# A change to a kernel

A Trainium2 kernel in raw Bass. Each change is traced through the code before it is run; then its result is given, and at the end why.

## The inputs

The reference program's inputs, by name, type and shape:

~~~text
x: float32 [128, 64, 128]
ctx_1024: float32 [128, 64, 128]
L0_ffn_gate_w: float32 [8, 128]
L0_ffn_w1: float32 [8, 128, 128]
L0_ffn_b1: float32 [8, 128]
L0_ffn_w2: float32 [8, 128, 128]
L0_ffn_b2: float32 [8, 128]
L0_ffn_w3: float32 [8, 128, 128]
L0_ffn_b3: float32 [8, 128]
L0_ffn_sw1: float32 [256, 128]
L0_ffn_sw2: float32 [256, 128]
L0_ffn_sw3: float32 [128, 256]
L1_xattn_Wq: float32 [128, 128]
L1_xattn_bq: float32 [128]
L1_xattn_qk_b: float32 [128]
L1_xattn_Wv: float32 [128, 128]
L1_xattn_bv: float32 [128]
L1_ffn_clip_x: float32 [1]
L1_ffn_clip_down: float32 [1]
L1_ffn_w_gate: float32 [352, 128]
L1_ffn_w_up: float32 [352, 128]
L1_ffn_w_down: float32 [128, 352]
~~~

## The kernel

This version passes the check below. Parts that the changes do not touch are left out, as marked.

~~~python
from contextlib import ExitStack
import concourse.bass as bass
from concourse import mybir
fp32 = mybir.dt.float32
fp32r = mybir.dt.float32r
bf16 = mybir.dt.bfloat16
i32 = mybir.dt.int32
ALU = mybir.AluOpType
ACT = mybir.ActivationFunctionType
AX = mybir.AxisListType
RMAX = bass.bass_isa.ReduceOp.max
P = 128
TOK = 8192
SEQ = 64
CH = 512
TPC = CH // P
NCH = TOK // CH
NT = TOK // P
EARLY = NT - 2 * TPC
E = 8
NB_FFN = 3
I_FFN = 352
EPS = 1e-5
QMAX = 127.0
MAGIC = 12582912.0
SPLIT = (0, 1, 2, 3, 4, 5, 6, 7)
WHOLE = tuple(e for e in range(E) if e not in SPLIT)
W1, W3, SW1, SW2, W2 = 0, 8, 16, 18, 20
NW = W2 + len(SPLIT)
SW3, W2_WHOLE = 0, 2
NF = W2_WHOLE + len(WHOLE)
SCORE_SCALE = (P / 16) ** -0.5
def build(nc, x, ctxT, wall, wfull, biases, b3rep, b3pick, gateT, wqT, wvT, wgu, wd, clips, ident, causal, down8, out):
    x_v = x.rearrange("(t p) d -> p t d", p=P)
    out_v = out.rearrange("(t p) d -> p t d", p=P)
    weight_dram = nc.dram_tensor("weight_by_tile", (NT * E, P), fp32).ap()
    mask_dram = nc.dram_tensor("mask_by_tile", (NT * E, P), bf16).ap()
    with ExitStack() as ctx:
        def sb(name, shape, dt=fp32):
            return ctx.enter_context(nc.sbuf_tensor(name, shape, dt))
        def sem(name):
            return ctx.enter_context(nc.semaphore(name))
        def tile4(ap):
            return ap.rearrange("p (t n) -> p t n", t=TPC)
        X = sb("X", [P, TOK])
# ... lines 46 to 73 left out
        gg = sb("gg", [P, 2, CH])
        work = sb("work", [P, 5 * CH])
        ga, zz, yy, yf = (work[:, i * CH:(i + 1) * CH] for i in range(4))
        b3a, b3b, b3c = (gg[0:24, 0, i * P:(i + 1) * P] for i in range(3))
        b3h = gg[0:24, 0, 3 * P:3 * P + P // 2].bitcast(bf16)
        wgu_all = gg[:, :, :].rearrange("p b n -> p (b n)")[:, 0:2 * NB_FFN * P]
# ... lines 80 to 87 left out
        HT = NT // 2
        GW = HT * E
# ... lines 90 to 103 left out
        mk = sb("mk", [P, 2 * CH], bf16)
        b3s = sb("b3s", [P, E, P], bf16)
        pick = sb("pick", [24, 3 + E])
        bias = sb("bias", [P, 19])
        bqk = sb("bqk", [P, 1])
# ... lines 109 to 127 left out
        nb_a = sb("nb_a", [P, 2, TPC])
        mv = [None, None] + [sb(f"mv{i}", [P, NT, 2]) for i in (2, 3)]
        sd = [None, None] + [sb(f"sd{i}", [P, NT]) for i in (2, 3)]
        rs = [None, None] + [sb(f"rs{i}", [P, NT]) for i in (2, 3)]
        mx = sb("mx", [P, TPC])
        rsum = sb("rsum", [P, TPC])
# ... lines 134 to 140 left out
        bank = [ctx.enter_context(nc.psum_tensor(f"bank{i}", [P, CH], fp32)) for i in range(8)]
# ... lines 142 to 157 left out
        LOADS = [(0, 1), (1, 1), (2, 1), (3, 1), (4, 4), (8, 8)]
        x_dma = [sem(f"x_dma{i}") for i in range(len(LOADS))]
        c_dma = [sem(f"c_dma{i}") for i in range(len(LOADS))]
        names = """consts weights_dma small_dma landed tables pool_consts act_consts
            amax_done wscale_done wgu_rounded wd_rounded diag_done wprep_pe wprep_done bqk_done b3_step b3_ready
            stat1_done stats1 sqrt1 recip1 xn_done base_done ctx_copied s_done sm_done o_done x1_done stat2_done stats2
            sqrt2 recip2 n2_done t2_done n2_copied n2_stored logits_done wh_done wl_done
            route shifted exp_g expclip routed route_t tr_copied
            weight_stored mask_stored
# ... lines 167 to 174 left out
        S = {n: sem(n) for n in names}
        def has(c, lag=0):
            return not isinstance(c, int) or 0 <= c - lag < NCH
        def skewed(engine, slot, lag):
            for c in range(lag):
                slot(c)
            with engine.Fori(lag, NCH) as c:
                slot(c)
            for c in range(NCH, NCH + lag):
                slot(c)
        def paired(engine, slot, lag, head=8, peeled=0, first=0):
            for c in range(first, head):
                slot(c, c % 2)
            with engine.Fori(head // 2, (NCH - peeled) // 2) as j:
                slot(2 * j, 0)
                slot(2 * j + 1, 1)
            for c in range(NCH - peeled, NCH + lag):
                slot(c, c % 2)
        def wait(engine, name, value):
            if not isinstance(value, int) or value > 0:
                engine.wait_ge(S[name], value)
        block = ctx.enter_context(nc.Block())
        @block.sync
        def _(sp):
            def load(i):
                c0, n = LOADS[i]
                sp.dma_start(X[:, c0 * CH:(c0 + n) * CH].rearrange("p (t d) -> p t d", d=P),
                             x_v[:, c0 * TPC:(c0 + n) * TPC, :]).then_inc(x_dma[i], 16)
                if i >= 2:
                    sp.dma_start(ctx_t[:, c0 * CH:(c0 + n) * CH], ctxT[:, c0 * CH:(c0 + n) * CH]).then_inc(c_dma[i], 16)
            def arrived(i):
                sp.wait_ge(x_dma[i], 16)
                sp.wait_ge(c_dma[i], 16)
                sp.sem_inc(S["landed"], LOADS[i][1])
# ... lines 209 to 219 left out
            arrived(3)
            small = ((bias[:, :], biases), (d8[:, :], down8), (b3a, b3rep), (pick[:, :], b3pick), (clip[:, :], clips.partition_broadcast(P)))
            for dst, src in small:
                sp.dma_start(dst, src).then_inc(S["small_dma"], 16)
# ... lines 224 to 228 left out
            def store_routes(half):
                sp.wait_ge(S["tr_copied"], half + 1)
                rows = slice(half * GW, (half + 1) * GW)
                for dram, tr, stored in ((weight_dram, g_tr, "weight_stored"), (mask_dram, g_mtr, "mask_stored")):
                    sp.dma_start(dram[rows, :].rearrange("(g p) k -> p g k", p=P), tr.rearrange("p (g k) -> p g k", k=P))\
                        .then_inc(S[stored], 16)
                sp.wait_ge(S["weight_stored"], 16 * (half + 1))
                sp.wait_ge(S["mask_stored"], 16 * (half + 1))
# ... lines 237 to 239 left out
            def broadcast(c, half):
                src = w_v[bass.ds(c, 1), :, half * 512:half * 512 + 512]
                src = src.rearrange("c t n -> (c t) n").partition_broadcast(P)
                sp.dma_start(wb[:, half, :, :], src).then_inc(S[f"wb_dma{half}"], 16)
            def masks(c):
                for part in range(3):
                    dst = mk[part * E:(part + 1) * E, bass.ds((c % 2) * CH, CH)].rearrange("e (t k) -> e t k", t=TPC)
                    src = k_v[bass.ds(c, 1), :, :, :].rearrange("c e t k -> (c e) t k")
                    sp.dma_start(dst, src).then_inc(S["mk_dma"], 16)
# ... lines 249 to 257 left out
            def hold(name, value):
                sp.wait_ge(S[name], value)
                sp.sem_inc(S["sp_held"], 1)
            def next_chunk(c):
                hold("xs_done", E * c - 4)
                broadcast(c, 0)
                hold("xs_done", E * c)
                broadcast(c, 1)
# ... lines 266 to 283 left out
        def _(pe):
# ... lines 285 to 288 left out
            def stage_a(c, p):
# ... lines 290 to 304 left out
                if has(c, 5):
                    wait(pe, "n2_done", c - 4)
                    wait(pe, "n2_stored", c - 6)
                    for t in range(TPC):
                        cols = slice(t * P, (t + 1) * P)
                        last = nc.tensor.transpose(t2_bank[1 - p][:, cols], n2[:, 1 - p, cols], id32[:, :])
                    last.then_inc(S["t2_done"], 1)
                if has(c, 6):
                    wait(pe, "n2_copied", c - 5)
                    for t in range(TPC):
                        half = 1 if isinstance(c, int) and c - 6 >= NCH // 2 else 0
                        col = ((c - 6 - half * NCH // 2) * TPC + t) * E
                        last = mm(logits_bank[half][:, bass.ds(col, E)], n2_now[:, p, t * P:(t + 1) * P],
                                  gate_w[:, :], start=True, stop=True)
                    last.then_inc(S["logits_done"], 1)
                if isinstance(c, int) and c == 18:
                    transpose_routes(0)
            def transpose_routes(half):
                pe.wait_ge(S["routed"], half + 1)
                for g in range(2):
                    cols = slice(g * P, (g + 1) * P)
                    nc.tensor.transpose(tr_bank[half][:, cols], g_a[:, cols], id32[:, :])
                    last = nc.tensor.transpose(mtr_bank[half][:, cols], g_mask[:, cols], id16[:, :])
                last.then_inc(S["route_t"], 1)
            paired(pe, stage_a, 6, peeled=2)
            def mm3(out, w, hi, lo, start=True, stop=True):
                mm(out, wh[:, w, :], hi, start=start, stop=False)
                mm(out, wh[:, w, :], lo, start=False, stop=False)
                return mm(out, wl[:, w, :], hi, start=False, stop=stop)
            def shared_block(c, i):
                mm3(bank[6][:, :], SW1 + i, nh[:, :], nl[:, :])
                mm3(bank[7][:, :], SW2 + i, nh[:, :], nl[:, :]).then_inc(S["ab_done"], 1)
            def stage_b(c, e):
                n = E * c + e
                here = has(c)
                if here and e == 0:
                    wait(pe, "nh_done", c + 1)
                    wait(pe, "nl_done", c + 1)
                    wait(pe, "zz_done", c)
                    wait(pe, "x2_done", c)
                    wait(pe, "mk_dma", 48 * (c + 1))
                    if isinstance(c, int) and c == 1:
                        wait(pe, "tr_copied", 2)
                    shared_block(c, 0)
                if here:
                    wait(pe, "xh_done", n + 1)
                    wait(pe, "xl_done", n + 1)
                    wait(pe, "silu_done", n - 1)
                    if (e - 2) % E in SPLIT:
                        wait(pe, "hh_done", split_count(c if e >= 2 else c - 1, (e - 2) % E))
                    mm3(p1_bank[e % 2], W1 + e, xh[:, e % 4, :], xl[:, e % 4, :]).then_inc(S["p1_done"], 1)
                    wait(pe, "m3_done", n - 1)
                    mm3(p3_bank[e % 2], W3 + e, xh[:, e % 4, :], xl[:, e % 4, :], stop=False)
                    mm(p3_bank[e % 2], b3s[:, e, :], mk[:, bass.ds((c % 2) * CH, CH)], start=False, stop=True)\
                        .then_inc(S["p3_done"], 1)
                k = (e - 3) % E
                if step_exists(c, e, 3):
                    wait(pe, "prod_done", n - 4)
                    if k in SPLIT:
                        wait(pe, "hh_done", split_count(c if e >= 3 else c - 1, k))
                        wait(pe, "hl_done", split_count(c if e >= 3 else c - 1, k))
                        mm3(p2_bank[k % 2], W2 + SPLIT.index(k), hh[:, k % 4, :], hl[:, k % 2, :])\
                            .then_inc(S["p2_done"], 1)
                    else:
                        wait(pe, "silu_done", n - 2)
                        mm(p2_bank[k % 2], wf[:, W2_WHOLE + WHOLE.index(k), :], hid_b[:, k % 4, :], start=True, stop=True)\
                            .then_inc(S["p2_done"], 1)
                if here and e == 2:
                    wait(pe, "ga_done", 2 * c + 1)
                    wait(pe, "g_done", 2 * c + 1)
                    shared_block(c, 1)
                if isinstance(c, int) and (c, e) == (0, 6):
                    wait(pe, "g_done", 2)
                    transpose_routes(1)
                if here and e == 5:
                    wait(pe, "g_done", 2 * c + 2)
                    wait(pe, "ga_done", 2 * c + 2)
                    for i in range(2):
                        last = mm(bank[6][:, :], wf[:, SW3 + i, :], gg[:, i, :], start=i == 0, stop=i == 1)
                    last.then_inc(S["z_done"], 1)
                if isinstance(c, int) and (c, e) == (NCH, 4):
                    wait(pe, "c_weights", 32)
                    wait(pe, "m3_done", E * NCH)
                    wait(pe, "prod_done", E * NCH)
                    stage_c(0, 0)
                if e == 6 and has(c, 1):
                    wait(pe, "acc_done", E * c)
                    wait(pe, "g_done", 2 * c + 2 if here else 2 * NCH)
                    for t in range(TPC):
                        cols = slice(t * P, (t + 1) * P)
                        last = nc.tensor.transpose(bank[7][:, cols], yf[:, cols], id32[:, :])
                    last.then_inc(S["yt_done"], 1)
            pe.wait_ge(S["wh_done"], 1)
            pe.wait_ge(S["wl_done"], 2)
            pe.wait_ge(S["b3_ready"], 1)
            pe.wait_ge(S["shifted"], 2)
            pe.wait_ge(S["tr_copied"], 1)
            def stage_c(c, p):
                if has(c):
                    wait(pe, "n3_done", c + 1)
                    wait(pe, "n3t_done", c)
                    for t in range(TPC):
                        cols = slice(t * P, (t + 1) * P)
                        last = nc.tensor.transpose(bank[0][:, cols], n3[:, p, cols], id32[:, :])
                    last.then_inc(S["t3_done"], 1)
                    wait(pe, "vt_done", c)
                    mm(bank[1][:, :], wv[:, :], ctx_t[:, bass.ts(c, CH)], start=True, stop=True).then_inc(S["vt_pe"], 1)
                if has(c, 2):
                    wait(pe, "probs_done", c - 1)
                    wait(pe, "pt_done", c - 2)
                    for t in range(TPC):
                        last = nc.tensor.transpose(bank[4][:, t * P:(t + 1) * P], pr[p][:, t, :], id32[:, :])
                    last.then_inc(S["pt_pe"], 1)
                if has(c):
                    wait(pe, "n3t_done", c + 1)
                    wait(pe, "qt_done", c)
                    mm(bank[2][:, :], wq[:, :], n3_t[:, p, :], start=True, stop=True).then_inc(S["qt_pe"], 1)
                if has(c, 1):
                    wait(pe, "vt_done", c)
                    wait(pe, "v_done", c - 1)
                    for t in range(TPC):
                        cols = slice(t * P, (t + 1) * P)
                        last = nc.tensor.transpose(bank[3][:, cols], v_t[:, 1 - p, cols], id32[:, :])
                    last.then_inc(S["v_pe"], 1)
                if has(c, 2):
                    wait(pe, "pt_done", c - 1)
                    wait(pe, "v_done", c - 1)
                    wait(pe, "x3_done", c - 2)
                    for t in range(TPC):
                        cols = slice(t * P, (t + 1) * P)
                        last = mm(bank[6][:, cols], pr_t[:, p, cols], v_tok[:, p, cols], start=True, stop=True)
                    last.then_inc(S["o3_pe"], 1)
                if has(c):
                    wait(pe, "qt_done", c + 1)
                    wait(pe, "vt_done", c + 1)
                    wait(pe, "sub_done", c - 1)
                    if isinstance(c, int) and c == 1:
                        wait(pe, "x2_done", NCH + 1)
                    for t in range(TPC):
                        for half in range(2):
                            cols = slice(t * P + half * SEQ, t * P + half * SEQ + SEQ)
                            last = mm(sc_bank[p][half * SEQ:(half + 1) * SEQ, t * SEQ:(t + 1) * SEQ], q_t[:, p, cols],
                                      v_t[:, p, cols], start=True, stop=True)
                    last.then_inc(S["sc_pe"], 1)
# ... lines 449 to 482 left out
            def stage_d2(c, p):
                wait(pe, "hq_dve", c + 1)
                wait(pe, "hq_act", c + 1)
                wait(pe, "scaled_done", c - 1)
                for t in range(TPC):
                    for b in range(NB_FFN):
                        last = mm(down_bank[p][:, t * P:(t + 1) * P], hq[:, p, b * CH + t * P:b * CH + (t + 1) * P],
                                  wdq[:, b * P:(b + 1) * P], start=b == 0, stop=b == NB_FFN - 1)
                last.then_inc(S["down_done"], 1)
            paired(pe, stage_d2, 0, head=2)
        @block.scalar
        def _(act):
            A = nc.scalar.activation
            for i in range(2):
                cols = slice(LOADS[i][0] * CH, (LOADS[i][0] + LOADS[i][1]) * CH)
                act.dma_start(ctx_t[:, cols], ctxT[:, cols]).then_inc(c_dma[i], 16)
            act.wait_ge(S["act_consts"], 1)
            def load_table(function):
                A(table_out[:, :], eps_t[:, :], function).then_inc(S["tables"], 1)
            load_table(ACT.Sqrt)
            def stage_a(c, p):
                if has(c, 1):
                    wait(act, "aggr1_done", c)
                    wait(act, "recip1", c - 2)
                    A(sd_a[:, 0, 1 - p, :], mv_a[:, 0, 1 - p, :, 1], ACT.Sqrt, bias=eps_t[:, :]).then_inc(S["sqrt1"], 1)
                if has(c):
                    wait(act, "landed", c + 1)
                    wait(act, "s_done", c - 1)
                    A(ctx_now[:, p, :], ctx_t[:, bass.ts(c, CH)], ACT.Copy).then_inc(S["ctx_copied"], 1)
                if has(c, 4):
                    wait(act, "aggr2_done", c - 3)
                    wait(act, "recip2", c - 5)
                    A(sd_a[:, 1, p, :], mv_a[:, 1, p, :, 1], ACT.Sqrt, bias=eps_t[:, :]).then_inc(S["sqrt2"], 1)
                if has(c, 6):
                    wait(act, "t2_done", c - 5)
                    wait(act, "logits_done", c - 7)
                    A(n2_now[:, p, :], t2_bank[p], ACT.Copy).then_inc(S["n2_copied"], 1)
                    A(n2_t[:, bass.ts(c - 6, CH)], t2_bank[p], ACT.Copy).then_inc(S["n2_stored"], 1)
                if has(c, 1):
                    wait(act, "nb1_done", c)
                    wait(act, "o_done", c - 2)
                    wait(act, "base_done", c - 2)
                    for t in range(TPC):
                        last = A(xn[:, 1 - p, t * P:(t + 1) * P], X[:, bass.ds(((c - 1) * TPC + t) * P, P)], ACT.Identity,
                                 scale=rs_a[:, 0, 1 - p, t:t + 1], bias=nb_a[:, 1 - p, t:t + 1])
                    last.then_inc(S["xn_done"], 1)
                if isinstance(c, int) and c == 14:
                    route_exp(0)
                if isinstance(c, int) and c in (16, 17):
                    act.wait_ge(S["weights_dma"], 48)
                    if c == 16:
                        A(wh[:, W2:NW, :], w2stage, ACT.Copy)
                    else:
                        A(wh[:, 0:W2, :], wstage, ACT.Copy).then_inc(S["wh_done"], 1)
                if isinstance(c, int) and c == 18:
                    copy_routes(0)
            def split_high(c):
                A(nh[:, :], n2_t[:, bass.ts(c, CH)], ACT.Copy).then_inc(S["nh_done"], 1)
            def route_exp(half):
                act.wait_ge(S["shifted"], half + 1)
                A(g_sc, g_a, ACT.Exp).then_inc(S["exp_g"], 1)
            def copy_routes(half):
                act.wait_ge(S["route_t"], half + 1)
                A(g_tr, tr_bank[half], ACT.Copy)
                A(g_mtr, mtr_bank[half], ACT.Copy).then_inc(S["tr_copied"], 1)
            paired(act, stage_a, 6, peeled=2)
            split_high(0)
            route_exp(1)
            act.wait_ge(S["small_dma"], 80)
            A(sig[:, :], clip[:, :], ACT.Exp, scale=-1.0).then_inc(S["expclip"], 1)
            load_table(ACT.Silu)
            def stage_b(c, e):
                n = E * c + e
                here = has(c)
                if isinstance(c, int) and (c, e) == (1, 1):
                    copy_routes(1)
                if here and e in (3, 6):
                    i = e // 3 - 1
                    wait(act, "ab_done", 2 * c + i + 1)
                    wait(act, "g_done", 2 * c + i)
                    A(ga, bank[6][:, :], ACT.Silu).then_inc(S["ga_done"], 1)
                if e == 1 and has(c, 1):
                    wait(act, "z_done", c)
                    wait(act, "zz_added", c - 1)
                    A(zz, bank[6][:, :], ACT.Copy).then_inc(S["zz_done"], 1)
                k = (e - 3) % E
                if step_exists(c, e, 3):
                    wait(act, "p1_done", n - 2)
                    wait(act, "hl_done", n - 4)
                    A(hid_b[:, k % 2, :], p1_bank[k % 2], ACT.Silu, bias=bias[:, k:k + 1]).then_inc(S["silu_done"], 1)
                    if k in SPLIT:
                        wait(act, "p2_done", n - 6)
                        A(hh[:, k % 4, :], p1_bank[k % 2], ACT.Silu, bias=bias[:, k:k + 1]).then_inc(S["hh_done"], 1)
                if here:
                    wait(act, "xs_done", n + 1)
                    wait(act, "p3_done", n - 3)
                    A(xh[:, e % 4, :], xs[:, e % 2, :], ACT.Copy).then_inc(S["xh_done"], 1)
                if step_exists(c, e, 3):
                    wait(act, "p3_done", n - 2)
                    wait(act, "prod_done", n - 6)
                    A(m3[:, k % 4, :], p3_bank[k % 2], ACT.Copy).then_inc(S["m3_done"], 1)
                if isinstance(c, int) and (c, e) == (NCH, 3):
                    sqrt3(0)
                if e == 6 and chunk_follows(c):
                    wait(act, "ab_done", 2 * (c + 1))
                    split_high(c + 1)
            def sqrt3(part):
                tiles = slice(0, EARLY) if part == 0 else slice(EARLY, NT)
                act.wait_ge(S["stats3"], NCH if part else NCH - 2)
                A(sd[2][:, tiles], mv[2][:, tiles, 1], ACT.Sqrt, bias=eps_t[:, :]).then_inc(S["sqrt3"], 1)
            steps(act, stage_b)
            act.wait_ge(S["bqk_done"], 1)
            act.wait_ge(S["pr_zero"], 1)
            def stage_c(c, p):
                if has(c):
                    wait(act, "t3_done", c + 1)
                    wait(act, "qt_pe", c - 1)
                    A(n3_t[:, p, :], bank[0][:, :], ACT.Copy).then_inc(S["n3t_done"], 1)
                    wait(act, "vt_pe", c + 1)
                    wait(act, "v_pe", c - 1)
                    wait(act, "sc_pe", c - 1)
                    A(v_t[:, p, :], bank[1][:, :], ACT.Identity, bias=bias[:, 18:19]).then_inc(S["vt_done"], 1)
                if has(c, 2):
                    wait(act, "pt_pe", c - 1)
                    wait(act, "o3_pe", c - 3)
                    A(pr_t[:, p, :], bank[4][:, :], ACT.Copy).then_inc(S["pt_done"], 1)
                if isinstance(c, int) and c == 1:
                    sqrt3(1)
                if has(c, 1):
                    wait(act, "sub_done", c)
                    wait(act, "pt_pe", c - 2)
                    for half in range(2):
                        rows = slice(half * SEQ, (half + 1) * SEQ)
                        A(pr[1 - p][rows, :, half * SEQ:(half + 1) * SEQ], sc[rows, 1 - p, :, :], ACT.Exp, scale=SCORE_SCALE)\
                            .then_inc(S["exp_done"], 1)
                if has(c):
                    wait(act, "qt_pe", c + 1)
                    A(q_t[:, p, :], bank[2][:, :], ACT.Identity, bias=bqk[:, :]).then_inc(S["qt_done"], 1)
                if has(c, 1):
                    wait(act, "v_pe", c)
                    wait(act, "o3_pe", c - 2)
                    A(v_tok[:, 1 - p, :], bank[3][:, :], ACT.Copy).then_inc(S["v_done"], 1)
# ... lines 625 to 652 left out
            def stage_d2(c, p):
                if has(c, 2):
                    wait(act, "hmagic_done", c - 1)
                    wait(act, "down_done", c - 3)
                    A(hq[:, p, 2 * CH:3 * CH], arena[:, bass.ds(((c - 2) * 3 + 2) * CH, CH)], ACT.Identity,
                      bias=minus_magic_t[:, :]).then_inc(S["hq_act"], 1)
                if has(c):
                    wait(act, "hclamp_done", c + 1)
                    hid = arena[:, bass.ds(c * 3 * CH, 3 * CH)]
                    A(hid, hid, ACT.Identity, scale=qs[:, 1, 3:4], bias=magic_t[:, :]).then_inc(S["hmagic_done"], 1)
            paired(act, stage_d2, 2, head=4)
        @block.vector
        def _(dve):
            V = nc.vector
            dve.sem_inc(S["x2_done"], 1)
            def prepare_d():
# ... lines 669 to 671 left out
                dve.wait_ge(S["amax_done"], 1)
                V.tensor_scalar(wgu_s[:, 0:7], wgu_s[:, 0:7], 1e-30, 1.0 / QMAX, ALU.max, ALU.mult).then_inc(S["amax_done"], 1)
                dve.wait_ge(S["amax_done"], 2)
                V.reciprocal(wgu_i[:, 0:7], wgu_s[:, 0:7]).then_inc(S["wscale_done"], 1)
                dve.wait_ge(S["wscale_done"], 1)
                for b in range(2 * NB_FFN):
                    V.tensor_scalar(wgu_f[:, b, :], wgu_f[:, b, :], wgu_i[:, b:b + 1], MAGIC, ALU.mult, ALU.add)
                V.tensor_scalar(wd_f, wd_f, wgu_i[:, 6:7], MAGIC, ALU.mult, ALU.add).then_inc(S["wscale_done"], 1)
                dve.wait_ge(S["wscale_done"], 2)
                V.tensor_scalar(wgu_q, wgu_all, MAGIC, None, ALU.subtract).then_inc(S["wgu_rounded"], 1)
                V.tensor_scalar(wd_q, wd_f, MAGIC, None, ALU.subtract).then_inc(S["wd_rounded"], 1)
                V.tensor_scalar(wd_diag, id32[:, :], wgu_s[:, 6:7], None, ALU.mult).then_inc(S["diag_done"], 1)
            def stats_rows(norm, c):
                for t in range(TPC):
                    last = V.bn_stats(stat[:, norm % 2, t, :], X[:, bass.ds((c * TPC + t) * P, P)])
                last.then_inc(S[f"stat{norm + 1}_done"], 1)
            def stats_aggregate(norm, c):
                dve.wait_ge(S[f"stat{norm + 1}_done"], c + 1)
                dve.sem_inc(S["dve_held"], 1)
                for t in range(TPC):
                    last = V.bn_aggr(mv_now[:, norm % 2, t, :], stat[:, norm % 2, t, :])
                last.then_inc(S[f"aggr{norm + 1}_done"], 1)
            def stats_keep(norm, c):
                dve.wait_ge(S[f"aggr{norm + 1}_done"], c + 1)
                V.tensor_copy(mv[norm][:, bass.ds(c * TPC, TPC), :], mv_now[:, norm % 2, :, :]).then_inc(S[f"stats{norm + 1}"], 1)
            def rows_a(norm, c):
                wait(dve, f"aggr{norm + 1}_done", c)
                stats_rows(norm, c)
            def aggregate_a(norm, c, p, used):
                for name in used:
                    wait(dve, name, c - 1)
                wait(dve, f"stat{norm + 1}_done", c + 1)
                dve.sem_inc(S["dve_held"], 1)
                for t in range(TPC):
                    last = V.bn_aggr(mv_a[:, norm, p, t, :], stat[:, norm, t, :])
                last.then_inc(S[f"aggr{norm + 1}_done"], 1)
            def stage_a(c, p):
# ... lines 709 to 717 left out
                if has(c, 1):
                    wait(dve, "recip1", c)
                    V.scalar_tensor_tensor(nb_a[:, 1 - p, :], mv_a[:, 0, 1 - p, :, 0], -1.0, rs_a[:, 0, 1 - p, :],
                                           ALU.mult, ALU.mult).then_inc(S["nb1_done"], 1)
                if has(c, 3):
                    wait(dve, "o_done", c - 2)
# ... lines 724 to 728 left out
                if has(c, 1):
                    wait(dve, "s_done", c)
                    wait(dve, "o_done", c - 2)
                    V.tensor_tensor(tile4(sm[:, 1 - p, :]), tile4(s_bank[1 - p]), cm[:, :].rearrange("p (a n) -> p a n", a=1)
                                    .broadcast_to([P, TPC, P]), ALU.mult).then_inc(S["sm_done"], 1)
                if isinstance(c, int) and c in (15, 16, 17):
                    route(0, 2 * c - 29)
                if has(c, 4):
# ... lines 737 to 739 left out
                if has(c, 3):
                    wait(dve, "x1_done", c - 2)
                    rows_a(1, c - 3)
                if isinstance(c, int) and c in (14, 15, 16, 17):
                    route(0, 2 * c - 28)
            count = [0]
            def link(instruction):
                count[0] += 1
                instruction.then_inc(S["route"], 1)
                dve.wait_ge(S["route"], count[0])
            def by_expert(ap):
                return ap.rearrange("p (t e) -> p t e", e=E)
            def per_tile(ap):
                return ap.rearrange("p (t a) -> p t a", a=1).broadcast_to([P, HT, E])
            def route(half, part):
                first = d8[:, :].rearrange("p (a e) -> p a e", a=1).broadcast_to([P, HT, E])
                if part == 0:
                    dve.wait_ge(S["logits_done"], (half + 1) * NCH // 2)
# ... lines 758 to 763 left out
                if part == 1:
                    dve.wait_ge(S["exp_g"], half + 1)
                    link(V.tensor_reduce(g_r, by_expert(g_sc), AX.X, ALU.add))
                    link(V.reciprocal(g_m, g_r))
                    link(V.tensor_tensor(by_expert(g_sc), by_expert(g_sc), per_tile(g_m), ALU.mult))
                if part in (2, 4):
                    src, hot = (g_sc, g_b) if part == 2 else (g_a, g_c)
                    link(V.tensor_reduce(g_m, by_expert(src), AX.X, ALU.max))
                    link(V.tensor_tensor(by_expert(hot), by_expert(src), per_tile(g_m), ALU.is_equal))
                    link(V.tensor_tensor(by_expert(hot), by_expert(hot), first, ALU.mult))
                if part in (3, 5):
                    hot = g_b if part == 3 else g_c
                    link(V.tensor_reduce(g_m, by_expert(hot), AX.X, ALU.max))
                    link(V.tensor_tensor(by_expert(hot), by_expert(hot), per_tile(g_m), ALU.is_equal))
                if part == 3:
                    link(V.scalar_tensor_tensor(g_a, g_b, -2.0, g_sc, ALU.mult, ALU.add))
                if part == 5:
                    link(V.tensor_tensor(g_b, g_b, g_c, ALU.add))
                if part == 6:
                    V.tensor_tensor(g_a, g_sc, g_b, ALU.mult)
                    V.tensor_copy(g_mask, g_b).then_inc(S["routed"], 1)
            def split_low(c):
                wait(dve, "nh_done", c + 1)
                V.tensor_tensor(nl[:, :], n2_t[:, bass.ts(c, CH)], nh[:, :].bitcast(fp32), ALU.subtract)\
                    .then_inc(S["nl_done"], 1)
            paired(dve, stage_a, 4, peeled=2)
            dve.wait_ge(S["wh_done"], 1)
            for stage, first, end in ((wstage, 0, W2), (w2stage, W2, NW)):
                V.tensor_tensor(wl[:, first:end, :], stage, wh[:, first:end, :].bitcast(fp32), ALU.subtract)\
                    .then_inc(S["wl_done"], 1)
            split_low(0)
            route(1, 0)
            def stage_b(c, e):
                n = E * c + e
                here = has(c)
                if here:
                    half = e // 4
                    wait(dve, f"wb_dma{half}", 16 * (c + 1))
                    wait(dve, "xh_done", n - 1)
                    wait(dve, "xl_done", n - 1)
                    V.tensor_tensor(tile4(xs[:, e % 2, :]), tile4(n2_t[:, bass.ts(c, CH)]),
                                    wb[:, half, :, e % 4 * P:(e % 4 + 1) * P], ALU.mult).then_inc(S["xs_done"], 1)
                if step_exists(c, e, 1):
                    k = (e - 1) % E
                    wait(dve, "xh_done", n)
                    wait(dve, "p3_done", n - 4)
                    V.tensor_tensor(xl[:, k % 4, :], xs[:, k % 2, :], xh[:, k % 4, :].bitcast(fp32), ALU.subtract)\
                        .then_inc(S["xl_done"], 1)
                if step_exists(c, e, 6):
                    k = (e - 6) % E
                    wait(dve, "p2_done", n - 5)
                    wait(dve, "m3_done", n - 5)
                    wait(dve, "acc_done", n - 9)
                    V.scalar_tensor_tensor(prod[:, k % 4, :], p2_bank[k % 2], bias[:, 8 + k:9 + k], m3[:, k % 4, :],
                                           ALU.add, ALU.mult).then_inc(S["prod_done"], 1)
                if isinstance(c, int) and (c, e) == (NCH, 6):
                    prepare_d()
                if here and e in (3, 6):
                    i = e // 3 - 1
                    wait(dve, "ga_done", 2 * c + i + 1)
                    wait(dve, "z_done", c)
                    V.tensor_tensor(gg[:, i, :], bank[7][:, :], ga, ALU.mult).then_inc(S["g_done"], 1)
                if e == 7 and chunk_follows(c):
                    wait(dve, "ab_done", 2 * (c + 1))
                    split_low(c + 1)
                if isinstance(c, int) and c == 0 and e < 6:
                    route(1, e + 1)
                if isinstance(c, int) and (c, e) == (NCH, 4):
                    recip3(0)
                if isinstance(c, int) and (c, e) == (0, 7):
                    dve.wait_ge(S["small_dma"], 80)
                    V.tensor_tensor(bqk[:, :], bias[:, 16:17], bias[:, 17:18], ALU.add).then_inc(S["bqk_done"], 1)
                    dve.wait_ge(S["expclip"], 1)
                    link(V.tensor_scalar(sig[:, :], sig[:, :], 1.0, None, ALU.add))
                    link(V.reciprocal(sig[:, :], sig[:, :]))
                if e == 1 and has(c, 2):
                    wait(dve, "yt_done", c)
                    cols = bass.ts(c - 2, CH)
                    V.tensor_tensor(X[:, cols], X[:, cols], bank[7][:, :], ALU.add).then_inc(S["x2_done"], 1)
                if e == 2 and has(c, 2):
                    wait(dve, "x2_done", c)
                    stats_rows(2, c - 2)
                if e == 3 and has(c, 2):
                    stats_aggregate(2, c - 2)
                    stats_keep(2, c - 2)
            def recip3(part):
                tiles = slice(0, EARLY) if part == 0 else slice(EARLY, NT)
                dve.wait_ge(S["sqrt3"], part + 1)
                V.reciprocal(rs[2][:, tiles], sd[2][:, tiles]).then_inc(S["recip3"], 1)
            steps(dve, stage_b)
            def stage_c(c, p):
                if isinstance(c, int) and c == 1:
                    recip3(1)
                if has(c, 1):
                    wait(dve, "sc_pe", c)
                    wait(dve, "sub_done", c - 1)
                    raw = sc_bank[1 - p].rearrange("p (t k) -> p t k", t=TPC)
                    V.tensor_reduce(mx[:, :], raw, AX.X, ALU.max).then_inc(S["max_done"], 1)
                x3 = X[:, bass.ts(c - 3, CH)] if has(c, 3) else None
                if has(c, 3):
                    wait(dve, "o3_pe", c - 2)
                    V.tensor_tensor(x3, x3, bank[6][:, :], ALU.add).then_inc(S["x3_done"], 1)
                if has(c, 1):
                    wait(dve, "max_done", c)
                    wait(dve, "exp_done", 2 * (c - 2))
                    V.tensor_tensor(sc[:, 1 - p, :, :], raw, mx[:, :].rearrange("p (t a) -> p t a", a=1)
                                    .broadcast_to([P, TPC, SEQ]), ALU.subtract).then_inc(S["sub_done"], 1)
                if has(c, 3):
                    wait(dve, "x3_done", c - 2)
                    stats_rows(3, c - 3)
                    stats_aggregate(3, c - 3)
                if has(c, 5):
                    wait(dve, "centred4", c - 4)
                    V.tensor_reduce(row_max[:, bass.ts(c - 5, TPC)], tile4(centred[:, bass.ts(c - 5, CH)]), AX.X, ALU.max,
                                    apply_absolute_value=True).then_inc(S["row_max_done"], 1)
                if has(c, 1):
                    wait(dve, "exp_done", 2 * c)
                    wait(dve, "rinv_done", c - 1)
                    V.tensor_reduce(rsum[:, :], pr[1 - p], AX.X, ALU.add).then_inc(S["sum_done"], 1)
                if has(c, 3):
                    stats_keep(3, c - 3)
                if has(c, 1):
                    wait(dve, "sum_done", c)
                    wait(dve, "probs_done", c - 2)
                    V.reciprocal(rinv[:, 1 - p, :], rsum[:, :]).then_inc(S["rinv_done"], 1)
# ... lines 889 to 894 left out
            def link_d(instruction):
                steps_done[0] += 1
                instruction.then_inc(S["qs_step"], 1)
                dve.wait_ge(S["qs_step"], steps_done[0])
            def quant_scale(j):
                dve.wait_ge(S["qs_all"], j + 1)
                link_d(V.scalar_tensor_tensor(qs[:, j, 2:3], qs[:, j, 1:2], 1.0 / QMAX, sig[:, j:j + 1], ALU.mult, ALU.mult))
                link_d(V.reciprocal(qs[:, j, 3:4], qs[:, j, 2:3]))
            link_d(V.tensor_tensor(norm_max, row_max, rs[3][:, :], ALU.mult))
            V.tensor_reduce(qs[:, 0, 0:1], norm_max, AX.X, ALU.max).then_inc(S["qs_own"], 1)
            quant_scale(0)
            V.tensor_scalar(step_scale[:, :], rs[3][:, :], qs[:, 0, 3:4], None, ALU.mult)
            V.tensor_scalar(wgu_i[:, 0:6], wgu_s[:, 0:6], qs[:, 0, 2:3], None, ALU.mult).then_inc(S["step_done"], 1)
            dve.wait_ge(S["step_done"], 1)
            def stage_d1(c, p):
# ... lines 910 to 924 left out
                if has(c, 2):
                    for b in range(2):
                        wait(dve, "sg_done", 3 * (c - 2) + b + 2)
                        V.scalar_tensor_tensor(arena[:, bass.ds(((c - 2) * 3 + b) * CH, CH)], bank[4 + b][:, :],
                                               wgu_i[:, 3 + b:4 + b], sg[:, b * CH:(b + 1) * CH], ALU.mult, ALU.mult)\
                            .then_inc(S["h_done"], 1)
            dve.wait_ge(S["wprep_done"], 1)
# ... lines 932 to 934 left out
            quant_scale(1)
            V.tensor_scalar(qs[:, 1, 4:5], qs[:, 1, 2:3], -QMAX - 1.0, None, ALU.mult)
            V.tensor_scalar(qs[:, 1, 5:6], qs[:, 1, 2:3], QMAX, None, ALU.mult)
            dve.wait_ge(S["wprep_done"], 1)
            V.tensor_scalar(down_scale[:, :], down_scale[:, :], qs[:, 1, 2:3], None, ALU.mult).then_inc(S["qs_dve"], 2)
            dve.wait_ge(S["qs_dve"], 2)
            def stage_d2(c, p):
                if has(c):
                    hid = arena[:, bass.ds(c * 3 * CH, 3 * CH)]
                    V.tensor_scalar(hid, hid, qs[:, 1, 4:5], qs[:, 1, 5:6], ALU.max, ALU.min).then_inc(S["hclamp_done"], 1)
                if has(c, 2):
                    wait(dve, "hmagic_done", c - 1)
                    wait(dve, "down_done", c - 3)
                    V.tensor_scalar(hq[:, p, 0:2 * CH], arena[:, bass.ds((c - 2) * 3 * CH, 2 * CH)], MAGIC, None,
                                    ALU.subtract).then_inc(S["hq_dve"], 1)
                if has(c, 3):
                    wait(dve, "down_done", c - 2)
                    wait(dve, "added_done", c - 4)
                    V.tensor_tensor(tile4(scaled[:, 1 - p, :]), tile4(down_bank[1 - p]),
                                    down_scale[:, :].rearrange("p (a n) -> p a n", a=1).broadcast_to([P, TPC, P]),
                                    ALU.mult).then_inc(S["scaled_done"], 1)
            paired(dve, stage_d2, 3, head=6)
        @block.gpsimd
        def _(pool):
            G = nc.gpsimd
            G.memset(eps_t[:, :], EPS)
            G.memset(magic_t[:, :], MAGIC)
            G.memset(minus_magic_t[:, :], -MAGIC).then_inc(S["act_consts"], 1)
            G.memset(mk[:, :], 0.0)
            G.memset(b3s[:, :, :], 0.0)
            pool.wait_ge(S["consts"], 48)
            G.tensor_copy(id16[:, :], id32[:, :]).then_inc(S["pool_consts"], 1)
            pool.wait_ge(S["pool_consts"], 1)
            count = [0]
            def link(instruction):
                count[0] += 1
                instruction.then_inc(S["b3_step"], 1)
                pool.wait_ge(S["b3_step"], count[0])
            def prepare_b3(part):
                if part == 0:
                    pool.wait_ge(S["small_dma"], 80)
                    rest = b3a
                else:
                    rest = b3b
                link(G.tensor_copy(b3h[:, :], rest))
                if part < 2:
                    link(G.tensor_tensor(b3b, rest, b3h[:, :], ALU.subtract))
                of_part = b3c if part == 0 else b3a
                link(G.tensor_scalar(of_part, b3h[:, :], pick[:, part:part + 1], None, ALU.mult))
                if part > 0:
                    link(G.tensor_tensor(b3c, b3c, b3a, ALU.add))
                if part == 2:
                    for e in range(E):
                        last = G.tensor_scalar(b3s[0:24, e, :], b3c, pick[:, 3 + e:4 + e], None, ALU.mult)
                    last.then_inc(S["b3_ready"], 1)
            def per_token(ap):
                return ap.rearrange("p (t a) -> p t a", a=1).broadcast_to([P, TPC, P])
            def normalise(dst, mean, inverse, c, centred, done):
                G.tensor_tensor(tile4(dst), tile4(X[:, bass.ts(c, CH)]), mean.broadcast_to([P, TPC, P]), ALU.subtract)\
                    .then_inc(S[centred], 1)
                pool.wait_ge(S[centred], c + 1)
                G.tensor_tensor(tile4(dst), tile4(dst), per_token(inverse), ALU.mult).then_inc(S[done], 1)
            def stage_a(c, p):
                if has(c):
                    wait(pool, "xn_done", c + 1)
                    cols = bass.ts(c, CH)
                    G.tensor_tensor(X[:, cols], X[:, cols], xn[:, p, :], ALU.add).then_inc(S["base_done"], 1)
                if has(c, 3):
                    wait(pool, "recip2", c - 2)
                    wait(pool, "t2_done", c - 4)
                    normalise(n2[:, 1 - p, :], mv_a[:, 1, 1 - p, :, 0:1], rs_a[:, 1, 1 - p, :], c - 3, "centred1", "n2_done")
                if isinstance(c, int) and c in (16, 17, 18):
                    prepare_b3(c - 16)
            paired(pool, stage_a, 3, peeled=2)
            def stage_b(c, e):
                if e in SPLIT and has(c):
                    wait(pool, "silu_done", E * c + e + 1)
                    wait(pool, "hh_done", split_count(c, e))
                    wait(pool, "p2_done", E * c + e - 1)
                    G.tensor_tensor(hl[:, e % 2, :], hid_b[:, e % 2, :], hh[:, e % 4, :].bitcast(fp32),
                                    ALU.subtract).then_inc(S["hl_done"], 1)
                if isinstance(c, int) and (c, e) == (NCH, 1):
                    pool.wait_ge(S["xl_done"], E * NCH)
                    pool.wait_ge(S["nh_done"], NCH)
                    pool.wait_ge(S["xs_done"], E * NCH)
                    G.memset(ones, 1.0)
                    G.memset(pr_flat, 0.0).then_inc(S["pr_zero"], 1)
                    pool.wait_ge(S["recip3"], 1)
                    stage_c(0, 0)
                if step_exists(c, e, 4) and e != 4:
                    k, chunk = (e - 4) % E, c if e > 4 else c - 1
                    n = E * chunk + k
                    wait(pool, "prod_done", n + 1)
                    wait(pool, "acc_done", n - 1 if k == 1 else n)
                    if k == 5:
                        wait(pool, "zz_added", chunk + 1)
                    if k == 7:
                        wait(pool, "yt_done", chunk + 1)
                        if isinstance(chunk, int) and chunk == 0:
                            wait(pool, "weight_stored", 32)
                            wait(pool, "mask_stored", 32)
                    G.tensor_tensor(yf if k == 7 else yy, prod[:, 0, :] if k == 1 else yy, prod[:, k % 4, :], ALU.add)\
                        .then_inc(S["acc_done"], 2 if k == 1 else 1)
# ... lines 1038 to 1041 left out
            def stage_c(c, p):
                if has(c, 3):
                    wait(pool, "rinv_done", c - 2)
                    G.tensor_tensor(pr[1 - p], pr[1 - p], per_token(rinv[:, 1 - p, :]), ALU.mult).then_inc(S["probs_done"], 1)
                if isinstance(c, int) and c == 3:
                    pool.wait_ge(S["recip3"], 2)
                if has(c):
                    wait(pool, "t3_done", c - 1)
                    tiles = bass.ts(c, TPC)
                    normalise(n3[:, p, :], mv[2][:, tiles, 0:1], rs[2][:, tiles], c, "centred2", "n3_done")
                if has(c, 5):
                    wait(pool, "stats4", c - 4)
                    mean = mv[3][:, bass.ts(c - 5, TPC), 0:1].broadcast_to([P, TPC, P])
                    G.tensor_tensor(tile4(centred[:, bass.ts(c - 5, CH)]), tile4(X[:, bass.ts(c - 5, CH)]), mean, ALU.subtract)\
                        .then_inc(S["centred4"], 1)
# ... lines 1057 to 1062 left out
            def stage_d1(c, p):
                if has(c):
                    tiles = bass.ts(c, TPC)
                    wait(pool, "norm_m_done", c - 1)
                    G.tensor_tensor(tile4(norm_q[:, p, :]), tile4(centred[:, bass.ts(c, CH)]), per_token(step_scale[:, tiles]),
                                    ALU.mult).then_inc(S["norm_q_done"], 1)
                if has(c, 2):
                    wait(pool, "up_done", c - 1)
                    G.tensor_tensor(arena[:, bass.ds(((c - 2) * 3 + 2) * CH, CH)], up_2, sg[:, 2 * CH:3 * CH], ALU.mult)\
                        .then_inc(S["h2_done"], 1)
            paired(pool, stage_d1, 2, head=4)
# ... lines 1074 to 1080 left out
def split_count(c, e):
    return len(SPLIT) * c + sum(k <= e for k in SPLIT)
def step_exists(c, e, lag):
    return not isinstance(c, int) or 0 <= E * c + e - lag < E * NCH
def chunk_follows(c):
    return not isinstance(c, int) or c < NCH - 1
def steps(engine, step):
    for n in range(E + E // 2):
        step(n // E, n % E)
    with engine.Fori(1, NCH - 1) as c:
        for e in range(E // 2, E):
            step(c, e)
        for e in range(E // 2):
            step(c + 1, e)
    for n in range(E * (NCH - 1) + E // 2, E * (NCH + 2)):
        step(n // E, n % E)
def kernel(x, ctx_1024, L0_ffn_gate_w, L0_ffn_w1, L0_ffn_b1, L0_ffn_w2, L0_ffn_b2, L0_ffn_w3, L0_ffn_b3, L0_ffn_sw1,
# ... lines 1098 to 1109 left out
    wfull = np.stack([np.asarray(b) for b in blocks], axis=1)
    biases = np.concatenate([np.asarray(a) for a in (L0_ffn_b1.T, L0_ffn_b2.T, L1_xattn_bq[:, None],
                                                     L1_xattn_qk_b[:, None], L1_xattn_bv[:, None])], axis=1)
    wgu = np.zeros((P, 2 * NB_FFN, P), f32)
    for j, w in enumerate((L1_ffn_w_gate, L1_ffn_w_up)):
# ... lines 1115 to 1119 left out
    ident = np.eye(P, dtype=f32)
    s, t = np.arange(P)[:, None], np.arange(P)[None, :]
    causal = ((s // SEQ == t // SEQ) & (s <= t)).astype(f32)
    down8 = np.tile(np.arange(E, 0, -1, dtype=f32), (P, 1))
    pick = np.zeros((3 * E, 3 + E), f32)
    for r in range(3 * E):
        pick[r, r // E] = 1.0
        pick[r, 3 + r % E] = 1.0
    ins = dict(
        x=np.asarray(x).reshape(TOK, P), ctxT=ctx2, wall=wall, wfull=wfull, biases=biases,
        b3rep=np.concatenate([np.asarray(L0_ffn_b3)] * 3, axis=0), b3pick=pick, gateT=np.asarray(L0_ffn_gate_w).T,
        wqT=np.asarray(L1_xattn_Wq).T, wvT=np.asarray(L1_xattn_Wv).T, wgu=wgu.reshape(P, -1), wd=wd,
        clips=np.concatenate([np.asarray(L1_ffn_clip_x), np.asarray(L1_ffn_clip_down)]), ident=ident, causal=causal,
# ... lines 1133 to 1135 left out
    args = {k: nc.dram_tensor(f"in_{k}", v.shape, mybir.dt.from_np(v.dtype), kind="ExternalInput").ap() for k, v in ins.items()}
    args["out"] = nc.dram_tensor("out", (TOK, P), fp32, kind="ExternalOutput").ap()
# ... lines 1138 to 1141 left out
~~~

## The check

Each version is built for the chip and then run in the instruction-level simulator with its race detector on. The run must end, and the outputs must be finite and agree with the reference within bounds. A version can fail by a data race, a semaphore race, a deadlock, NaN or inf, wrong values, a read of memory that it has not written, or a refusal by the build. The simulator fills memory that was never written with NaN and refuses most reads of bytes that still belong to an earlier tile.

## Change 1, to the kernel above

~~~diff
--- before.py
+++ after.py
@@ -355,6 +355,8 @@
                     mm3(p1_bank[e % 2], W1 + e, xh[:, e % 4, :], xl[:, e % 4, :]).then_inc(S["p1_done"], 1)
                     wait(pe, "m3_done", n - 1)
                     mm3(p3_bank[e % 2], W3 + e, xh[:, e % 4, :], xl[:, e % 4, :], stop=False)
+                    if isinstance(c, int) and (c, e) == (0, 0):
+                        wait(pe, "b3_ready", 1)
                     mm(p3_bank[e % 2], b3s[:, e, :], mk[:, bass.ds((c % 2) * CH, CH)], start=False, stop=True)\
                         .then_inc(S["p3_done"], 1)
                 k = (e - 3) % E
@@ -396,7 +398,7 @@
                     last.then_inc(S["yt_done"], 1)
             pe.wait_ge(S["wh_done"], 1)
             pe.wait_ge(S["wl_done"], 2)
-            pe.wait_ge(S["b3_ready"], 1)
+            pe.wait_ge(S["n2_stored"], NCH)
             pe.wait_ge(S["shifted"], 2)
             pe.wait_ge(S["tr_copied"], 1)
             def stage_c(c, p):
@@ -536,6 +538,7 @@
                         A(wh[:, 0:W2, :], wstage, ACT.Copy).then_inc(S["wh_done"], 1)
                 if isinstance(c, int) and c == 18:
                     copy_routes(0)
+                    split_high(0)
             def split_high(c):
                 A(nh[:, :], n2_t[:, bass.ts(c, CH)], ACT.Copy).then_inc(S["nh_done"], 1)
             def route_exp(half):
@@ -546,7 +549,6 @@
                 A(g_tr, tr_bank[half], ACT.Copy)
                 A(g_mtr, mtr_bank[half], ACT.Copy).then_inc(S["tr_copied"], 1)
             paired(act, stage_a, 6, peeled=2)
-            split_high(0)
             route_exp(1)
             act.wait_ge(S["small_dma"], 80)
             A(sig[:, :], clip[:, :], ACT.Exp, scale=-1.0).then_inc(S["expclip"], 1)
@@ -822,6 +824,8 @@
                     i = e // 3 - 1
                     wait(dve, "ga_done", 2 * c + i + 1)
                     wait(dve, "z_done", c)
+                    if isinstance(c, int) and (c, e) == (0, 3):
+                        wait(dve, "b3_ready", 1)
                     V.tensor_tensor(gg[:, i, :], bank[7][:, :], ga, ALU.mult).then_inc(S["g_done"], 1)
                 if e == 7 and chunk_follows(c):
                     wait(dve, "ab_done", 2 * (c + 1))
@@ -984,9 +988,9 @@
                 if part > 0:
                     link(G.tensor_tensor(b3c, b3c, b3a, ALU.add))
                 if part == 2:
-                    for e in range(E):
-                        last = G.tensor_scalar(b3s[0:24, e, :], b3c, pick[:, 3 + e:4 + e], None, ALU.mult)
-                    last.then_inc(S["b3_ready"], 1)
+                    G.tensor_tensor(b3s[0:24, :, :], b3c.rearrange("p (a n) -> p a n", a=1).broadcast_to([24, E, P]),
+                                    pick[:, 3:3 + E].rearrange("p (e a) -> p e a", a=1).broadcast_to([24, E, P]),
+                                    ALU.mult).then_inc(S["b3_ready"], 1)
             def per_token(ap):
                 return ap.rearrange("p (t a) -> p t a", a=1).broadcast_to([P, TPC, P])
             def normalise(dst, mean, inverse, c, centred, done):
~~~

### Trace

1. The hunks in order.
 - PE `stage_b`: a wait `b3_ready >= 1` at (0, 0), between the third `mm3` product of `p3_bank[0]` and the bias matmul that reads `b3s` and `mk`.
 - PE prologue to stage B: `b3_ready >= 1` becomes `n2_stored >= NCH`, that is 16.
 - ACT `stage_a`: `split_high(0)` is issued at c = 18, after `copy_routes(0)`. It reads `n2_t[:, 0:512]`, writes `nh`, and increments `nh_done`.
 - ACT: the old `split_high(0)` after `paired` is removed.
 - DVE `stage_b`: a wait `b3_ready >= 1` at (0, 3), before the first write of `gg[:, 0, :]`.
 - Pool `prepare_b3(2)`: eight `tensor_scalar` calls become one `tensor_tensor` over `b3s[0:24, :, :]`, shape [24, 8, 128], with `b3c` and `pick` broadcast.

2. The bias matmul. Who writes its operands? Pool clears all of `mk` and `b3s` at its start, and later fills `b3s[0:24]`. SP fills `mk` rows 0 to 23. PE waits for `mk_dma >= 48` at (0, 0), then runs `shared_block`, p1 and three p3 products, and now waits for `b3_ready`. The first read of `b3s` and of the cleared rows of `mk` comes after that wait. Later steps (0, 1) to (17, 7) are behind it on PE's queue. The earlier matmuls read `wh`, `wl`, `nh`, `nl`, `xh` and `xl`, none of which Pool's bias preparation writes in the printed lines. This closes.

3. Can that wait hang? `prepare_b3` runs on Pool for c = 16, 17 and 18. Pool's lag is 3, so its last slots are `range(14, 19)`, and c = 18 exists. At c = 18 Pool first waits for `recip2 >= 16` and `t2_done >= 14`. Both come from stage A of DVE and PE, not from stage B. Inside the helper `b3_step` is waited on after each linked step. The increment therefore does not depend on PE's (0, 0), and no cycle forms.

4. The single-shot increment. Previously the last of eight instructions incremented `b3_ready` once; now the only instruction does, also once. Both new waits ask for 1. Does the arithmetic agree? Old: `b3s[r, e, n] = b3c[r, n] * pick[r, 3 + e]`. New: in0 is `b3c` viewed [24, 1, 128] and repeated over e; in1 is `pick[:, 3:11]` viewed [24, 8, 1] and repeated over n. The element (r, e, n) is the same product, and with pick at 0 or 1 it rounds to bf16 alike.

5. Are the new operands legal? All three start at partition 0, span 24 partitions and lie in SBUF, so Pool touches no PSUM. Partitions come from dim 0; the zero steps are in later dims of inputs, not of the output. A middle broadcast stands in DVE's `cm` operand and an inner one in `per_token`, used on Pool. `b3c` was completed through `link`, a semaphore wait, which the Trainium skill's GPSIMD page demands where cores could differ. `pick` came with `small_dma >= 80`. The earlier memset of `b3s` stays ordered by Pool's own wait for `pool_consts >= 1`, on a copy that Pool issues after it. Nothing is refused on these grounds.

6. `gg`. `b3a`, `b3b`, `b3c` and `b3h` are slices of `gg[0:24, 0, :]`, up to column 448 of 512. The old PE wait protected them: no `ab_done`, hence no `ga_done`, arrived before `b3_ready`. Now PE may run `shared_block(0, 0)` while Pool still prepares. ACT's `ga` write at (0, 3) goes to `work`, a different tensor. DVE's write to `gg[:, 0, :]` is the first conflict, and the new DVE wait stands directly before it. The second write, at (0, 6), follows on the same queue. PE's first read of `gg` is at e = 5, behind `g_done >= 2`. No stage-B write to `gg` escapes.

7. The PSUM side of moving `split_high(0)`. ACT's last stage-A slots are c = 19, 20 and 21, each reading `t2_bank[p]` twice: for `n2_now`, then for `n2_t`. The old `nh_done` came after them and so covered those reads for PE's first stage-B writes. Now `nh_done` reaches 1 after c = 18, when `n2_stored` stands at 13. Could `shared_block` or `p1_bank` overwrite a bank that ACT still reads? `n2_stored` takes one increment per c = 6 to 21, 16 in all, on the second of the two copies. PE waits for 16 before stage B, which covers both reads of every slot. ACT needs only `t2_done` 16 and `logits_done` 14 at c = 21, both produced by PE before that wait. The replacement neither leaves a read open nor deadlocks.

8. Other banks: `logits_bank` is covered by `shifted >= 2`, and `tr_bank[0]` with `mtr_bank[0]` by `tr_copied >= 1`; both waits stay.

9. Source of the early split. Chunk 0 of `n2_t` is written at c = 6, head part; the split reads it at c = 18. The slots 18 to 21 write chunks 12 to 15, which are disjoint columns. `has(c, 6)` stands before the c == 18 block, and `split_high` is defined before `paired` is called, so the closure resolves. c = 18 is a Python int in `range(14, 22)`.

10. DVE `split_low(0)` waits for `nh_done >= 1` and reads chunk 0 and `nh`. ACT is strict FIFO by the Trainium skill, so chunk 0 was stored before. Its write `nl` follows DVE's own stage A and `wl`. DVE's later `xs` reads of chunk c are ordered by `xh_done`: for c = 1, `xh_done >= 7`, and every `xh` copy follows ACT's slot 21. Chunks 12 to 15 are thus stored before they are read. `split_high(1)` at (0, 6) still waits for `ab_done >= 2`, so `nh` is not replaced under PE.

11. Does `nh` or `nl` share bytes with a stage-A buffer? Their declarations are in left-out lines. `wstage` sharing with `nh` would already have raced, since DVE reads `wstage` without ACT waiting for `wl_done`. `n2_now` likewise: the old split waited for `logits_done` 14 only. `n2` cannot be excluded from print, because slots 19 to 21 used to impose `t2_done` 16. No printed line makes it an alias, so it remains a residual risk.

12. Buffers of the second routing half: `route(1, 0)` still waits for `logits_done >= 16`, hence for PE past its c = 18 transposes of `g_a`. `route_exp(1)` still follows ACT's stage A. Their order is unchanged (`route` itself is partly left out).

13. Weighing. Each dependency carried by the removed `b3_ready` wait is taken over at `b3s` and `gg`, and the one carried by late `nh_done` is taken over by `n2_stored >= 16`. The riskiest new access is PE's first stage-B write into banks that ACT read at c = 21, closed by `pe.wait_ge(S["n2_stored"], NCH)`. The forecast is a pass, with unseen placement of `nh` and `nl` as the remaining doubt.

Verdict before the run: it passes the check (chance of passing: 84 in 100).

### Result

The version passed the check.

## Why change 1 passed

A near version failed with a data race:

~~~text
RaceCondition: Single-core race (core 0)
WRITE(gg) without proper synchronization with prior op READ(gg) which is Pool instruction #70, but this WRITE is only synchronized with Pool instructions through #67.
Prior Instruction I-4764 :  PL TensorTensor wait:S[b3_step]>=9 out=[dt.float32@gg_set+256:[[1024, 24], [1, 128]]] in=[dt.float32@gg_set+256:[[1024, 24], [1, 128]], dt.float32@gg_set:[[1024, 24], [1, 128]]] op=AluOpType.add  update:S[b3_step]++1
Current Instruction I-3469 : DVE TensorTensor wait:S[ga_done]>=1 out=[dt.float32@gg_set:[[1024, 128], [1, 512]]] in=[dt.float32@bank7_set:[[512, 128], [1, 512]], dt.float32@work_set:[[2560, 128], [1, 512]]] op=AluOpType.mult  update:S[g_done]++1
~~~

From that version to this one:

~~~diff
--- before.py
+++ after.py
@@ -825,4 +825,6 @@
                     wait(dve, "ga_done", 2 * c + i + 1)
                     wait(dve, "z_done", c)
+                    if isinstance(c, int) and (c, e) == (0, 3):
+                        wait(dve, "b3_ready", 1)
                     V.tensor_tensor(gg[:, i, :], bank[7][:, :], ga, ALU.mult).then_inc(S["g_done"], 1)
                 if e == 7 and chunk_follows(c):
~~~

The weakest place is the scratch space of the bias preparation. `b3a`, `b3b`, `b3c` and `b3h` lie in `gg[0:24, 0, :]`. Before the change, `pe.wait_ge(S["b3_ready"], 1)` stood ahead of all of PE's stage B, so `ab_done`, then `ga_done`, then DVE's first write of `gg` came after Pool had finished. Now PE starts stage B earlier and waits only before the `b3s` matmul of (0, 0), after the first `shared_block`. That wait protects `b3s`. It comes before `shared_block(0, 1)`, but DVE's (0, 3) write needs only the first `ab_done`.

The near version lacked the DVE wait. Its message pairs DVE's write of `gg`, waiting for `ga_done` at 1, with a Pool add that reads `gg+256` and `gg`, that is `b3c` and `b3a`. The add waits for `b3_step` at 9. The links number 3, 4 and 3, ten in all, so it is the last link, in part 2. `wait(dve, "b3_ready", 1)` orders the write behind it and behind the product that reads `b3c`. The rule, from the message and the code: a write needs a semaphore path from every earlier reader of its bytes on another engine.

The earlier `nh_done` no longer covers ACT's last reads of `t2_bank`; `pe.wait_ge(S["n2_stored"], NCH)` does, since sixteen slots increment it. Removing that line was not run.

The trace in hindsight. The forecast was right. Step 6 decided it: it found that the bias scratch aliases `gg`, named DVE's first write as the conflict, and placed the new wait directly before it, which is what the near version's message confirms. Step 7 closed the other moved order with `n2_stored` at 16. Step 11 rested on left-out declarations of `nh` and `nl`; the pass shows no conflict in the simulator from their placement, and says nothing about the chip. Step 12 leaned on a partly printed `route`.

To carry over. When a wait at the head of a phase is moved down to the first reader of its result, list also the scratch bytes its producer used, and check that each later writer of those bytes on any engine still has a semaphore path from the producer.
